# Four-direction selective scan block with gated mixing, then softmax attention

A Trainium2 kernel in raw Bass, and a series of changes to it. Each change is traced through the code, then its result is given.

For each batch the kernel runs four stages over chunks of 512 positions: normalise, project and convolve; scan in four orders; mix with the gate and add the input; then attend over all 4096 positions. Each engine runs its own instruction stream, and `barrier` joins all five between stages, while inside a stage every hand-over is a named semaphore whose counts run on across chunks and batches. Several semaphores are raised once by the vector engine at setup, so that the first waits for a free buffer pass at once. In the last stage the tensor engine interleaves `scores`, `theta`, `top`, `weigh`, `shift` and `output` for neighbouring chunks. PSUM bank 7 is shared in turn by the theta projection, the denominator spread, the two output parts and the shift row.

## The inputs

The reference program's inputs, by name, type and shape:

~~~text
x: float32 [8, 192, 64, 64]
L0_conv_ln_w: float32 [192]
L0_conv_ln_b: float32 [192]
L0_conv_in_proj_w: float32 [384, 192]
L0_conv_conv_w: float32 [192, 1, 3, 3]
L0_conv_conv_b: float32 [192]
L0_conv_x_proj_w: float32 [4, 20, 192]
L0_conv_dt_proj_w: float32 [4, 192, 12]
L0_conv_dt_proj_b: float32 [4, 192]
L0_conv_A_log: float32 [4, 192, 4]
L0_conv_Ds: float32 [4, 192]
L0_conv_out_norm_w: float32 [192]
L0_conv_out_norm_b: float32 [192]
L0_conv_out_proj_w: float32 [192, 192]
L1_conv_g_w: float32 [96, 192]
L1_conv_g_b: float32 [96]
L1_conv_theta_w: float32 [96, 192]
L1_conv_theta_b: float32 [96]
L1_conv_phi_w: float32 [96, 192]
L1_conv_phi_b: float32 [96]
L1_conv_W_w: float32 [192, 96]
L1_conv_W_b: float32 [192]
~~~

## The kernel

This version passes the check below. Parts that the changes do not touch are left out, as marked.

~~~python
from contextlib import ExitStack
import numpy as np
import concourse.bass as bass
from concourse import mybir
F32 = mybir.dt.float32
F32R = mybir.dt.float32r
ALU = mybir.AluOpType
ACT = mybir.ActivationFunctionType
AX = mybir.AxisListType
B, C, HH, WW = 8, 192, 64, 64
L = HH * WW
P = 128
R = C - P
NS, RANK, K = 4, 12, 4
O = 96
T = 512
NCH = L // T
RPC = T // WW
NX = RANK + 2 * NS
NT = NS + NS // 2
NP = NT // 2
LO = 32
PW = WW + 2
G = K * NCH
MT = L // P
MP = MT // 2
ALOG_MAX = 85.0
V_LNW, V_LNB, V_CB, V_DS, V_ONW, V_ONB, V_WB = 0, 2, 4, 6, 14, 16, 18
V_A, V_TAP, V_TB, V_PB, NV = 20, 44, 62, 63, 64
def build(nc, nb, x, vec, w_in, w_x, w_dt, sel, fold, ident, w_out, w_att, gb, w_w, out):
# ... lines 31 to 33 left out
    with ctx:
        def sb(name, shape, dt=F32, where=ctx):
            return where.enter_context(nc.sbuf_tensor(name, shape, dt))
        def sem(name):
            return ctx.enter_context(nc.semaphore(name))
        pad0 = sb("pad0", [P, PW * PW])
        pad1 = sb("pad1", [P, PW * PW])
        gate = sb("gate", [P, 2, L])
        ux = ExitStack()
# ... lines 43 to 67 left out
        ones = sb("ones", [P, P])
        padi = [pad0[:, :].rearrange("p (h w) -> p h w", w=PW), pad1[:, :].rearrange("p (h w) -> p h w", w=PW)]
        Y = [pad0, pad1]
        def chunk(t, c, order, lo=0, hi=P):
            if order == 0:
                return t[lo:hi, bass.ds(c * T, T)].rearrange("p (a b) -> p a b", b=WW)
            return t[lo:hi, 0:L].rearrange("p (h w) -> p w h", w=WW)[:, bass.ds(c * RPC, RPC), :]
        def flat(ap):
            return ap.rearrange("p (a b) -> p a b", b=WW)
# ... lines 77 to 126 left out
        ps = ctx.enter_context(nc.psum_tensor("ps", [P, 8, T], F32))
        s_load = sem("s_load")
        stage_done = sem("stage_done")
        mark = sem("mark")
        stages = 4
        def barrier(eng, b, n):
            eng.sem_inc(mark, 1)
            eng.drain().then_inc(stage_done, 1)
            eng.wait_ge(stage_done, b * (5 * stages) + (5 * (n + 1) + 5))
            eng.sem_inc(mark, 1)
        S = {n: sem(n) for n in (
            "consts_set", "borders_set", "scan_set", "att_set", "thc_set",
            "x_loaded0", "x_loaded1", "x_free", "mean_ready", "dev_ready", "sq_ready", "var_ready", "rstd_ready",
            "scaled", "norm_ready", "z_ready", "xc_ready", "zs_ready", "gate_ready", "pre_copied", "tap_ready",
            "conv_link", "conv_ready", "cs_ready", "u_ready",
            "xdbl_ready", "xd_ready", "xhi_ready", "xlo_ready", "dtpre_ready", "soft_ready", "res_ready", "sp_ready",
            "dt_ready", "du_ready", "dA_ready", "bbc_ready", "bs_ready", "cbc_ready", "dbu_ready", "scan_link",
            "hc_ready", "summed", "y_added", "zero_h",
            "yt_ready", "mix_link", "gated_ready", "mixed", "x1_ready", "phi_ready", "phf_ready", "phh_ready", "phl_ready",
            "gt_ready", "gth_ready", "gtl_ready",
            "theta_ready", "thf_ready", "thh_ready", "thl_ready", "top_ready", "top_read", "nmx_ready", "shift_ready",
            "thc_ready", "st_ready", "pf_ready", "ph_ready", "pl_ready", "pv_ready", "yraw_ready", "rden_ready",
            "rb_ready", "yn_ready", "wy_ready", "fin_ready", "out_stored")}
        block = ctx.enter_context(nc.Block())
        LOADS = [(vecs[:, :], vec), (win0[:, :], w_in[0:P]), (win1[:, :], w_in[P:C]), (wx0[:, :], w_x[0:P]), (wx1[:, :], w_x[P:2 * P]),
                 (wdt[:, :], w_dt), (foldw[:, :], fold), (eye[:, :], ident), (wo0[:, :], w_out[0:P]), (wo1[:, :], w_out[P:C]),
                 (wa0[:, :], w_att[0:P]), (wa1[:, :], w_att[P:C]), (gbr[:, :], gb), (ww[:, :], w_w), (gate[0:64, 0, 0:12 * P], sel)]
        NL = 16 * len(LOADS)
        def run_chunks(eng, b, body):
            def place(k, n):
                return n if k < 2 else NCH - 1 - n
# ... lines 158 to 186 left out
        def run_attend(eng, attend):
            attend(0, 0, False, True)
            with eng.Fori(0, (NCH - 2) // 2) as cc:
                for e in range(2):
                    attend(cc * 2 + (1 + e), (1 + e) % 2, True, True)
            attend(NCH - 1, 1, True, False)
        TOPS = [0] + [1] * 10 + [2] * 3 + [0] * 2
        FIRST_TOP = [sum(TOPS[:m]) for m in range(MP)]
        assert sum(TOPS) == MP
        LAG = 2
        RB_AT, WY_AT, WR_AT = 4, 7, 9
        @block.sync
        def _(sp):
            for dst, src in LOADS:
                sp.dma_start(dst, src).then_inc(s_load, 16)
            sp.wait_ge(s_load, NL)
            barrier(sp, 0, -1)
            with sp.Fori(0, nb) as b:
                def loads(n):
                    with sp.Fori(0, NCH // 2) as cc:
                        for q in range(2):
                            i = (b * 2 + n) * NCH + cc * 2 + q
                            sp.wait_ge(S["x_free"], i + 1)
                            sl = bass.ds((cc * 2 + q) * T, T)
                            sp.dma_start(xa[:, q, :], xr[b, 0:P, sl]).then_inc(S[f"x_loaded{q}"], 16)
                            sp.dma_start(xb[:, q, :], xr[b, P:C, sl]).then_inc(S[f"x_loaded{q}"], 16)
                loads(0)
                barrier(sp, b, 0)
                barrier(sp, b, 1)
                loads(1)
                barrier(sp, b, 2)
                with sp.Fori(0, NCH) as c:
                    sp.wait_ge(S["fin_ready"], (b * NCH + c) * 2 + 4)
                    sl = bass.ds(c * T, T)
                    sp.dma_start(outr[b, 0:P, sl], fa[:, 0, :]).then_inc(S["out_stored"], 16)
                    sp.dma_start(outr[b, P:C, sl], fa[0:R, 1, :]).then_inc(S["out_stored"], 16)
                sp.wait_ge(S["out_stored"], b * (32 * NCH) + (32 * NCH + 32))
                barrier(sp, b, 3)
        @block.tensor
        def _(pe):
            mm = pe.matmul
            barrier(pe, 0, -1)
            def mean_of(bank, a, r, s):
                mm(ps[:, bank, :], avg[:, :], a, start=True, stop=False)
                mm(ps[:, bank, :], avg[0:R, :], r, start=False, stop=True).then_inc(S[s], 1)
            with pe.Fori(0, nb) as b:
                def two(bank, part):
                    w0 = slice(part * P, part * P + P)
                    mm(ps[:, bank, :], win0[:, w0], na[:, :], start=True, stop=False)
                    return mm(ps[:, bank, :], win1[:, w0], nb_[:, :], start=False, stop=True)
                def step(c, par, which):
                    i, j = b * NCH + c, b * NCH + (c + 1)
                    n = (b * 2) * NCH + (c + 1)
                    q = 1 - par
                    if "n" in which:
                        pe.wait_ge(S[f"x_loaded{q}"], (b * 2) * (16 * NCH) + (c + 1 - q) * 16 + 32)
                        mean_of(0, xa[:, q, :], xb[:, q, :], "mean_ready")
                    if "p" in which:
                        pe.wait_ge(S["norm_ready"], i * 2 + 4)
                        pe.wait_ge(S["gate_ready"], i + 1)
                        two(4, 2)
                        two(5, 3).then_inc(S["z_ready"], 1)
                    if "n" in which:
                        pe.wait_ge(S["sq_ready"], n * 2 + 2)
                        mean_of(1, sqa[:, :], sqb[:, :], "var_ready")
                    if "p" in which:
                        pe.wait_ge(S["tap_ready"], i * 2 + 2)
                        two(2, 0)
                        two(3, 1).then_inc(S["xc_ready"], 1)
# ... lines 256 to 294 left out
                            xdbl(nk, ncx, g + 1)
                        if not (last and q == NP - 1):
                            if q == NP - 1:
                                pe.wait_ge(S["xlo_ready"], g + 3)
                            pe.wait_ge(S["bs_ready"], s + 2)
                            spread("B", (q + 1) % NP, par if q < NP - 1 else 1 - par)
                        pe.wait_ge(S["hc_ready"], s + 2)
                        spread("C", q, par)
                        if q > 0:
                            sumstates(q - 1, g, s)
                        if q == 0 and not last:
                            dtproj(nk, g + 1)
                    sumstates(NP - 1, g, g * NP + NP)
                g_0 = b * G
                xdbl(0, 0, g_0)
                dtproj(0, g_0)
                pe.wait_ge(S["xlo_ready"], g_0 + 2)
                spread("B", 0, 0)
                run_chunks(pe, b, body)
                barrier(pe, b, 1)
                def step(c, par, which):
                    i, j = b * NCH + c, b * NCH + (c + 1)
                    n = (b * 2 + 1) * NCH + (c + 1)
                    q = 1 - par
                    if "n" in which:
                        pe.wait_ge(S["yt_ready"], j + 1)
                        mean_of(0, pad0[:, bass.ds((c + 1) * T, T)], yt[:, q, :], "mean_ready")
                    if "p" in which:
                        pe.wait_ge(S["gated_ready"], i * 2 + 4)
                        for bank, lo, hi in ((2, 0, P), (3, P, C)):
                            mm(ps[0:hi - lo, bank, :], wo0[:, lo:hi], oa[:, :], start=True, stop=False)
                            m = mm(ps[0:hi - lo, bank, :], wo1[:, lo:hi], ob[:, :], start=False, stop=True)
                        m.then_inc(S["mixed"], 1)
                    if "n" in which:
                        pe.wait_ge(S["sq_ready"], n * 2 + 2)
                        mean_of(1, sqa[:, :], sqb[:, :], "var_ready")
                    if "p" in which:
                        pe.wait_ge(S["x1_ready"], i * 2 + 2)
                        pe.wait_ge(S["phl_ready"], i + 1)
                        mm(ps[0:O, 4, :], wa0[:, O:2 * O], na[:, :], start=True, stop=False)
                        mm(ps[0:O, 4, :], wa1[:, O:2 * O], nb_[:, :], start=False, stop=True)\
                            .then_inc(S["phi_ready"], 1)
                        pe.wait_ge(S["gtl_ready"], i + 1)
                        for t in range(T // P):
                            dst = ps[:, 5, t * P:t * P + O]
                            mm(dst, na[:, t * P:(t + 1) * P], wa0[:, 2 * O:3 * O], start=True, stop=False)
                            mm(dst, nb_[:, t * P:(t + 1) * P], wa1[:, 2 * O:3 * O], start=False, stop=False)
                            m = mm(dst, ones[0:1, :], gbr[:, :], start=False, stop=True)
                        m.then_inc(S["gt_ready"], 1)
                run_mix(pe, step)
                barrier(pe, b, 2)
                def theta(c, i, before):
                    if before:
                        pe.wait_ge(S["fin_ready"], i * 2 - 2)
                    mm(ps[0:O, 7, :], wa0[:, 0:O], pad0[:, bass.ds(c * T, T)], start=True, stop=False)
                    mm(ps[0:O, 7, :], wa1[:, 0:O], pad1[0:R, bass.ds(c * T, T)], start=False, stop=True)\
                        .then_inc(S["theta_ready"], 1)
                def top(j, i):
                    t, m = j // 4, j % 4
                    if j == 0:
                        pe.wait_ge(S["thh_ready"], i + 1)
                    pe.wait_ge(S["top_read"], i * MP + (j + 1))
                    for e in range(2):
                        mc = (2 * m + e) * T
                        q = mm(ps[:, 5 + e, :], thn[0][:, t * P:(t + 1) * P], phh[0:O, mc:mc + T],
                               start=True, stop=True)
                    q.then_inc(S["top_ready"], 1)
                def shift(i):
                    pe.wait_ge(S["nmx_ready"], i + 1)
                    for t in range(4):
                        q = mm(ps[O:O + 1, 7, t * P:(t + 1) * P], nmx[:, t:t + 1], eye[:, :], start=True, stop=True)
                    q.then_inc(S["shift_ready"], 1)
                def scores(mp, i, par):
                    s = i * MP + mp
                    if mp == 0:
                        pe.wait_ge(S["thc_ready"], i + 1)
                    pe.wait_ge(S["pf_ready"], s + 1)
                    for e in range(2):
                        m = 2 * mp + e
                        dst = ps[:, 2 * (mp % 2) + e, :]
                        kk = phh[:, m * P:(m + 1) * P]
                        mm(dst, kk, thc[par][0][:, :], start=True, stop=False)
                        mm(dst, phl[:, m * P:(m + 1) * P], thc[par][0][:, :], start=False, stop=False)
                        q = mm(dst, kk, thc[par][1][:, :], start=False, stop=True)
                    q.then_inc(S["st_ready"], 1)
                def weigh(mp, i):
                    s = i * MP + mp
                    pe.wait_ge(S["pl_ready"], s + 3)
                    if mp == 0:
                        pe.wait_ge(S["yraw_ready"], i + 1)
                    for e in range(2):
                        m = 2 * mp + e
                        dst = ps[0:O + 1, 4, :]
                        mm(dst, gth[:, m, :], ph[:, mp % 2, e, :], start=(m == 0), stop=False)
                        mm(dst, gtl[:, m, :], ph[:, mp % 2, e, :], start=False, stop=False)
                        q = mm(dst, gth[:, m, :], pl[:, mp % 2, e, :], start=False, stop=(m == MT - 1))
                    q.then_inc(S["pv_ready"], 1)
                def spread_den(i):
                    pe.wait_ge(S["rden_ready"], i + 1)
                    mm(ps[0:O, 7, :], ones[O:O + 1, 0:O], rden[O:O + 1, :], start=True, stop=True)\
                        .then_inc(S["rb_ready"], 1)
                def output(i, part):
                    if part == 0:
                        pe.wait_ge(S["yn_ready"], i + 2)
                    else:
                        pe.wait_ge(S["fin_ready"], i * 2 + 3)
                    lo, hi = ((0, P), (P, C))[part]
                    mm(ps[0:hi - lo, 7, :], ww[:, lo:hi], yn[:, :], start=True, stop=True).then_inc(S["wy_ready"], 1)
                i_0 = b * NCH
                def attend(c, par, before, nxt):
                    i = i_0 + c
                    for mp in range(MP):
                        scores(mp, i, par)
                        if mp == 0 and nxt:
                            theta(c + 1, i + 1, before)
                        if nxt:
                            for j in range(FIRST_TOP[mp], FIRST_TOP[mp] + TOPS[mp]):
                                top(j, i + 1)
                        if mp >= LAG:
                            weigh(mp - LAG, i)
                        elif before:
                            weigh(mp - LAG + MP, i - 1)
                        if before:
                            if mp == RB_AT:
                                if nxt:
                                    pe.wait_ge(S["thf_ready"], i + 2)
                                spread_den(i - 1)
                            if mp == WY_AT:
                                output(i - 1, 0)
                            if mp == WR_AT:
                                output(i - 1, 1)
                        if nxt and mp == MP - 2:
                            if before:
                                pe.wait_ge(S["fin_ready"], i * 2 + 2)
                            shift(i + 1)
                theta(0, i_0, False)
                for j in range(MP):
                    top(j, i_0)
                shift(i_0)
                run_attend(pe, attend)
                last = i_0 + (NCH - 1)
                for mp in range(MP - LAG, MP):
                    weigh(mp, last)
                spread_den(last)
                output(last, 0)
                output(last, 1)
                barrier(pe, b, 3)
        @block.scalar
        def _(act):
            A = act.activation
            act.preload_act_table_set("natural_log_exp_and_others")
            act.wait_ge(s_load, NL)
            A(selr[:, :], gate[0:64, 0, 0:12 * P], ACT.Copy)
            act.wait_ge(S["consts_set"], 1)
            A(negA[:, :], negA[:, :], ACT.Exp).then_inc(S["consts_set"], 1)
            barrier(act, 0, -1)
            with act.Fori(0, nb) as b:
                def squares(n):
                    act.wait_ge(S["dev_ready"], n * 2 + 2)
                    A(sqa[:, :], da[:, :], ACT.Square).then_inc(S["sq_ready"], 1)
                    A(sqb[:, :], db[:, :], ACT.Square).then_inc(S["sq_ready"], 1)
                def deviation(n):
                    act.wait_ge(S["var_ready"], n + 1)
                    A(lnv[:, :], ps[:, 1, :], ACT.Ln, bias=eps[:, :]).then_inc(S["rstd_ready"], 1)
                    act.wait_ge(S["rstd_ready"], n * 2 + 1)
                    A(rstd[:, :], lnv[:, :], ACT.Exp, scale=-0.5).then_inc(S["rstd_ready"], 1)
# ... lines 461 to 466 left out
                def step(c, par, which):
                    i, j = b * NCH + c, b * NCH + (c + 1)
                    n = (b * 2) * NCH + (c + 1)
                    if "n" in which:
                        squares(n)
                    if "u" in which:
                        w = b * NCH + (c - 3)
                        act.wait_ge(S["conv_ready"], w * 2 + 2)
                        act.wait_ge(S["u_ready"], w + 1)
                        sigmoid(cs[:, :, :], u[:, :, bass.ds((c - 3) * T, T)], "cs_ready", w * 3)
                    if "p" in which:
                        act.wait_ge(S["z_ready"], i + 1)
                        act.wait_ge(S["gate_ready"], i + 1)
                        sigmoid(zs[:, :, :], ps[:, 4:6, :], "zs_ready", i * 3)
                    if "n" in which:
                        deviation(n)
                    if "p" in which:
                        act.wait_ge(S["xc_ready"], i + 1)
                        for r in range(2):
                            A(padi[r][:, bass.ds(c * RPC + 1, RPC), 1:1 + WW], flat(ps[:, 2 + r, :]), ACT.Copy)\
                                .then_inc(S["pre_copied"], 1)
                        for r in range(2):
                            A(u[:, r, bass.ds(c * T, T)], ps[:, 2 + r, :], ACT.Identity,
                              bias=vecs[:, V_CB + r:V_CB + r + 1],
                              scale=vecs[:, V_TAP + 9 * r + 4:V_TAP + 9 * r + 5]).then_inc(S["tap_ready"], 1)
                run_project(act, step)
                barrier(act, b, 0)
# ... lines 494 to 534 left out
                def copy_rem(c, q):
                    A(yt[:, q, :], pad1[R:P, bass.ds(c * T, T)], ACT.Copy).then_inc(S["yt_ready"], 1)
                def step(c, par, which):
                    i, j = b * NCH + c, b * NCH + (c + 1)
                    n = (b * 2 + 1) * NCH + (c + 1)
                    if "n" in which:
                        squares(n)
                        deviation(n)
                    if "p" in which:
                        act.wait_ge(S["x1_ready"], i * 2 + 2)
                        A(pad0[:, bass.ds(c * T, T)], na[:, :], ACT.Copy)
                        A(pad1[0:R, bass.ds(c * T, T)], nb_[:, :], ACT.Copy)
                        act.wait_ge(S["phi_ready"], i + 1)
                        A(phf[:, :], ps[0:O, 4, :], ACT.Identity, bias=vecs[0:O, V_PB:V_PB + 1])\
                            .then_inc(S["phf_ready"], 1)
                        act.wait_ge(S["phf_ready"], i + 1)
                        A(phh[0:O, bass.ds(c * T, T)], phf[:, :], ACT.Copy).then_inc(S["phh_ready"], 1)
                        if not isinstance(c, int) or c + 2 < NCH:
                            copy_rem(c + 2, par)
                        act.wait_ge(S["gt_ready"], i + 1)
                        A(gth[:, bass.ds(c * 4, 4), 0:O], ps[:, 5, :].rearrange("p (t n) -> p t n", n=P)[:, :, 0:O],
                          ACT.Copy).then_inc(S["gth_ready"], 1)
                        act.wait_ge(S["phl_ready"], i + 2)
# ... lines 558 to 574 left out
                def read_sum(i):
                    act.wait_ge(S["pv_ready"], i * MP + (MP + 2))
                    act.wait_ge(S["yn_ready"], i + 1)
                    A(yraw[:, :], ps[0:O + 1, 4, :], ACT.Copy).then_inc(S["yraw_ready"], 1)
                i_0 = b * NCH
                def attend(c, par, before, nxt):
                    i = i_0 + c
                    for mp in range(MP):
                        s = i * MP + mp
                        act.wait_ge(S["st_ready"], s + 1)
                        act.wait_ge(S["pl_ready"], s + 1)
                        A(pf[:, mp % 2, :, :], ps[:, 2 * (mp % 2):2 * (mp % 2) + 2, :], ACT.Exp)\
                            .then_inc(S["pf_ready"], 1)
                        if mp == 0 and nxt:
                            split_theta(i + 1)
                        if mp == LAG and before:
                            read_sum(i - 1)
                        act.wait_ge(S["pf_ready"], s + 3)
                        act.wait_ge(S["pv_ready"], s + 1)
                        A(ph[:, mp % 2, :, :], pf[:, mp % 2, :, :], ACT.Copy).then_inc(S["ph_ready"], 1)
                        if mp == MP - 1 and nxt:
                            take_theta(i + 1, 1 - par)
                split_theta(i_0)
                act.wait_ge(S["thc_set"], b * 2 + 2)
                take_theta(i_0, 0)
                run_attend(act, attend)
                read_sum(i_0 + (NCH - 1))
                barrier(act, b, 3)
        @block.gpsimd
        def _(pool):
            pool.wait_ge(s_load, NL)
            pool.memset(avg[:, :], 1.0 / C)
            pool.memset(ones[:, :], 1.0)
            pool.memset(eps[:, :], 1e-5)
            barrier(pool, 0, -1)
            with pool.Fori(0, nb) as b:
                for t in padi:
                    for edge in (t[:, 0:1, :], t[:, PW - 1:PW, :], t[:, 1:PW - 1, 0:1], t[:, 1:PW - 1, PW - 1:PW]):
                        m = pool.memset(edge, 0.0)
                        m.then_inc(S["borders_set"], 1)
                def step(c, par, which):
                    j = b * NCH + (c + 1)
                    if "u" in which:
                        w = b * NCH + (c - 3)
                        pool.wait_ge(S["cs_ready"], w * 3 + 3)
                        sl = bass.ds((c - 3) * T, T)
                        pool.tensor_tensor(u[:, :, sl], u[:, :, sl], cs[:, :, :], ALU.mult).then_inc(S["u_ready"], 1)
                    if "n" in which:
                        pool.wait_ge(S["scaled"], j * 2 + 2)
                        if "p" in which:
                            pool.wait_ge(S["xc_ready"], j)
                        pool.sem_inc(mark, 1)
                        pool.tensor_scalar(na[:, :], da[:, :], vecs[:, V_LNW:V_LNW + 1], vecs[:, V_LNB:V_LNB + 1],
                                           ALU.mult, ALU.add).then_inc(S["norm_ready"], 1)
                        pool.tensor_scalar(nb_[:, :], db[:, :], vecs[0:R, V_LNW + 1:V_LNW + 2],
                                           vecs[0:R, V_LNB + 1:V_LNB + 2], ALU.mult, ALU.add)\
                            .then_inc(S["norm_ready"], 1)
                run_project(pool, step)
                barrier(pool, b, 0)
                def residue(g):
                    pool.wait_ge(S["res_ready"], g * 2 + 2)
                    pool.wait_ge(S["soft_ready"], g * 3 + 3)
                    pool.tensor_tensor(zl[:, :, :], zl[:, :, :], ze[:, :, :], ALU.add).then_inc(S["sp_ready"], 1)
                def times_u(k, c, g):
                    pool.wait_ge(S["dt_ready"], g + 2)
                    pool.wait_ge(S["dbu_ready"], g * NP + 2)
                    for r in range(2):
                        m = pool.tensor_tensor(flat(du[:, r, :]), flat(dt[:, r, :]), chunk(u[:, r], c, k % 2), ALU.mult)
                        m.then_inc(S["du_ready"], 1)
                    pool.wait_ge(S["du_ready"], g * 2 + 2)
                def drive(q, s, slot):
                    pool.wait_ge(S["bs_ready"], s + 2)
                    pool.wait_ge(S["hc_ready"], s + 1)
                    r = 0 if 2 * q < NS else 1
                    pool.tensor_tensor(dbu[:, slot, :, :], bs[:, slot, :, :],
                                       du[:, r:r + 1, :].to_broadcast([P, 2, T]), ALU.mult).then_inc(S["dbu_ready"], 1)
                def body(k, c, par, g, nk, ncx, last):
                    for q in range(NP):
                        s = g * NP + q
                        if q == NP - 1 and not last:
                            times_u(nk, ncx, g + 1)
                        if not (last and q == NP - 1):
                            drive((q + 1) % NP, s + 1, (par * NP + q + 1) % 2)
                        if q == 0 and not last:
                            residue(g + 1)
                g_0 = b * G
                residue(g_0)
                times_u(0, 0, g_0)
                drive(0, g_0 * NP, 0)
                run_chunks(pool, b, body)
                barrier(pool, b, 1)
                barrier(pool, b, 2)
                barrier(pool, b, 3)
        @block.vector
        def _(dve):
            TT, TS, STT = dve.tensor_tensor, dve.tensor_scalar, dve.scalar_tensor_tensor
            dve.wait_ge(s_load, NL)
            TS(negA[:, :], vecs[:, V_A:V_A + K * NT], ALOG_MAX, None, ALU.min).then_inc(S["consts_set"], 1)
            for r in range(2):
                dve.tensor_reduce(dsum[:, r:r + 1], vecs[:, V_DS + 4 * r:V_DS + 4 * r + 4], AX.X, ALU.add)
            dve.wait_ge(S["consts_set"], 2)
            TS(negA[:, :], negA[:, :], -1.0, None, ALU.mult)
            for name, n in (("x_free", 2), ("fin_ready", 2), ("gated_ready", 2), ("norm_ready", 2), ("gate_ready", 1), ("tap_ready", 2), ("u_ready", 1),
                            ("xlo_ready", 1), ("dt_ready", 1), ("hc_ready", 2), ("summed", 4), ("y_added", 1),
                            ("bs_ready", 1), ("dbu_ready", 2), ("dtpre_ready", 1), ("phl_ready", 1), ("gtl_ready", 1),
                            ("top_read", 1), ("pf_ready", 2), ("yraw_ready", 1), ("pv_ready", 2), ("pl_ready", 2),
                            ("yn_ready", 1), ("out_stored", 32)):
                dve.sem_inc(S[name], n)
            barrier(dve, 0, -1)
            def link(ins, name, n):
                ins.then_inc(S[name], 1)
                dve.wait_ge(S[name], n)
            with dve.Fori(0, nb) as b:
                def deviate(n, srca, srcb):
                    dve.wait_ge(S["mean_ready"], n + 1)
                    TT(da[:, :], srca, ps[:, 0, :], ALU.subtract).then_inc(S["dev_ready"], 1)
                    TT(db[:, :], srcb, ps[0:R, 0, :], ALU.subtract).then_inc(S["dev_ready"], 1)
                def convolve(r, c):
                    w = b * NCH + c
                    acc = chunk(u[:, r], c, 0)
                    n = 0
                    for t in range(9):
                        if t == 4:
                            continue
                        dy, dx = t // 3, t % 3
                        src = padi[r][:, bass.ds(c * RPC + dy, RPC), dx:dx + WW]
                        ins = STT(acc, src, vecs[:, V_TAP + 9 * r + t:V_TAP + 9 * r + t + 1], acc, ALU.mult, ALU.add)
                        n += 1
                        if n < 8:
                            link(ins, "conv_link", w * 14 + (r * 7 + n))
                    ins.then_inc(S["conv_ready"], 1)
                def step(c, par, which):
                    i, j = b * NCH + c, b * NCH + (c + 1)
                    n = (b * 2) * NCH + (c + 1)
                    q = 1 - par
                    if "n" in which:
                        dve.wait_ge(S["norm_ready"], j * 2 + 2)
                        deviate(n, xa[:, q, :], xb[:, q, :])
                        dve.wait_ge(S["dev_ready"], n * 2 + 2)
                        dve.sem_inc(S["x_free"], 1)
                    if "c" in which:
                        dve.wait_ge(S["borders_set"], b * 8 + 8)
                        if isinstance(c, int) and c > NCH:
                            dve.wait_ge(S["tap_ready"], (b * NCH + (c - 2)) * 2 + 4)
                        else:
                            dve.wait_ge(S["tap_ready"], (b * NCH + (c - 1)) * 2 + 4)
                        convolve(0, c - 2)
                    if "n" in which:
                        dve.wait_ge(S["rstd_ready"], n * 2 + 2)
                        TT(da[:, :], da[:, :], rstd[:, :], ALU.mult).then_inc(S["scaled"], 1)
                        TT(db[:, :], db[:, :], rstd[0:R, :], ALU.mult).then_inc(S["scaled"], 1)
                    if "p" in which:
                        dve.wait_ge(S["zs_ready"], i * 3 + 3)
                        TT(gate[:, :, bass.ds(c * T, T)], ps[:, 4:6, :], zs[:, :, :], ALU.mult)\
                            .then_inc(S["gate_ready"], 1)
                    if "c" in which:
                        convolve(1, c - 2)
# ... lines 732 to 735 left out
                dve.wait_ge(S["zero_h"], b * (K + 1) + 2)
                dve.sem_inc(S["scan_set"], 1)
                def low_half(par, g):
                    dve.wait_ge(S["xhi_ready"], g + 1)
                    TT(xhl[par][LO:LO + 32, :], ps[LO:LO + 32, 0, :], xhl[par][LO:LO + 32, :].bitcast(F32),
                       ALU.subtract).then_inc(S["xlo_ready"], 1)
                def residue(g):
                    dve.wait_ge(S["soft_ready"], g * 3 + 2)
                    TS(ze[:, :, :], za[:, :, :], 1.0, -1.0, ALU.add, ALU.add).then_inc(S["res_ready"], 1)
                    dve.wait_ge(S["res_ready"], g * 2 + 1)
                    TT(ze[:, :, :], za[:, :, :], ze[:, :, :], ALU.subtract).then_inc(S["res_ready"], 1)
                def softplus(g):
                    dve.wait_ge(S["sp_ready"], g + 1)
                    STT(dt[:, :, :], ps[:, 6:8, :], 0.0, zl[:, :, :], ALU.max, ALU.add).then_inc(S["dt_ready"], 1)
# ... lines 750 to 759 left out
                def times_c(par, q, s):
                    dve.wait_ge(S["scan_link"], s * 2 + 2)
                    dve.wait_ge(S["cbc_ready"], s + 1)
                    dve.wait_ge(S["summed"], s + 4)
                    TT(hc[:, :, :], h[:, par, 2 * q:2 * q + 2, :], ps[:, 4:6, :], ALU.mult).then_inc(S["hc_ready"], 1)
                def add_y(k, c, g):
                    dve.wait_ge(S["summed"], g * NP + (NP + 4))
                    if isinstance(c, int) or k >= 2:
                        dve.sem_inc(mark, 1)
                    for r, (lo, bank) in enumerate(((0, 1), (R, 0))):
                        y = chunk(Y[r], c, k % 2, lo, P)
# ... lines 771 to 776 left out
                def body(k, c, par, g, nk, ncx, last):
                    for q in range(NP):
                        s = g * NP + q
                        scans(k, par, q, s, (par * NP + q) % 2)
                        times_c(par, q, s)
                        if q == 0 and not last:
                            low_half(1 - par, g + 1)
                            residue(g + 1)
                        if q == 1 and not last:
                            dve.wait_ge(S["dA_ready"], g * NT + NT)
                            dve.wait_ge(S["du_ready"], g * 2 + 2)
                            softplus(g + 1)
                    add_y(k, c, g)
                    if nk != k and not last:
                        end = T - 1 if nk < 2 else 0
                        dve.memset(h[:, par, :, end:end + 1], 0.0).then_inc(S["zero_h"], 1)
                        dve.wait_ge(S["zero_h"], b * (K + 1) + (k + 3))
                        dve.sem_inc(mark, 1)
                g_0 = b * G
                low_half(0, g_0)
                residue(g_0)
                softplus(g_0)
                run_chunks(dve, b, body)
                barrier(dve, b, 1)
                for t, v in ((phh[O:O + 1, :], 1.0), (phl[O:O + 1, :], 0.0), (gth[:, :, O:O + 1], 1.0),
                             (gtl[:, :, O:O + 1], 0.0)):
                    dve.memset(t.bitcast(F32), v).then_inc(S["att_set"], 1)
                def step(c, par, which):
                    i, j = b * NCH + c, b * NCH + (c + 1)
                    n = (b * 2 + 1) * NCH + (c + 1)
                    if "n" in which:
                        dve.wait_ge(S["gated_ready"], j * 2 + 2)
                        deviate(n, pad0[:, bass.ds((c + 1) * T, T)], yt[:, 1 - par, :])
                    if "p" in which:
                        dve.wait_ge(S["mixed"], i + 1)
                        dve.wait_ge(S[f"x_loaded{par}"], (b * 2 + 1) * (16 * NCH) + (c - par) * 16 + 32)
                        dve.wait_ge(S["gtl_ready"], i + 1)
                        TT(na[:, :], ps[:, 2, :], xa[:, par, :], ALU.add).then_inc(S["x1_ready"], 1)
                        TT(nb_[:, :], ps[0:R, 3, :], xb[:, par, :], ALU.add).then_inc(S["x1_ready"], 1)
                        dve.wait_ge(S["x1_ready"], i * 2 + 2)
                        dve.sem_inc(S["x_free"], 1)
                    if "n" in which:
                        dve.wait_ge(S["rstd_ready"], n * 2 + 2)
                        at = j * 4
                        link(TT(da[:, :], da[:, :], rstd[:, :], ALU.mult), "mix_link", at + 1)
                        link(TT(db[:, :], db[:, :], rstd[0:R, :], ALU.mult), "mix_link", at + 2)
                        link(TS(da[:, :], da[:, :], vecs[:, V_ONW:V_ONW + 1], vecs[:, V_ONB:V_ONB + 1],
                                ALU.mult, ALU.add), "mix_link", at + 3)
                        link(TS(db[:, :], db[:, :], vecs[0:R, V_ONW + 1:V_ONW + 2], vecs[0:R, V_ONB + 1:V_ONB + 2],
                                ALU.mult, ALU.add), "mix_link", at + 4)
                        sl = bass.ds((c + 1) * T, T)
                        TT(oa[:, :], da[:, :], gate[:, 0, sl], ALU.mult).then_inc(S["gated_ready"], 1)
                        TT(ob[:, :], db[:, :], gate[0:R, 1, sl], ALU.mult).then_inc(S["gated_ready"], 1)
                    if "p" in which:
                        sl = bass.ds(c * T, T)
                        dve.wait_ge(S["phh_ready"], i + 1)
                        TT(phl[0:O, sl], phf[:, :], phh[0:O, sl].bitcast(F32), ALU.subtract)\
                            .then_inc(S["phl_ready"], 1)
                        dve.wait_ge(S["gth_ready"], i + 1)
                        gs = bass.ds(c * 4, 4)
                        TT(gtl[:, gs, 0:O], ps[:, 5, :].rearrange("p (t n) -> p t n", n=P)[:, :, 0:O],
                           gth[:, gs, 0:O].bitcast(F32), ALU.subtract).then_inc(S["gtl_ready"], 1)
                run_mix(dve, step)
                barrier(dve, b, 2)
                def low_theta(i):
                    dve.wait_ge(S["thh_ready"], i + 1)
                    TT(thn[1][:, :], thf[:, :], thn[0][:, :].bitcast(F32), ALU.subtract).then_inc(S["thl_ready"], 1)
                def top(j, i):
                    dve.wait_ge(S["top_ready"], i * MP + (j + 1))
                    dve.tensor_reduce(mx[:, j // 4, j % 4:j % 4 + 1], ps[:, 5:7, :], AX.XY, ALU.max)\
                        .then_inc(S["top_read"], 1)
# ... lines 848 to 852 left out
                def low_exp(mp, s):
                    dve.wait_ge(S["ph_ready"], s + 1)
                    TT(pl[:, mp % 2, :, :], pf[:, mp % 2, :, :], ph[:, mp % 2, :, :].bitcast(F32), ALU.subtract)\
                        .then_inc(S["pl_ready"], 1)
                def invert(i):
                    dve.wait_ge(S["yraw_ready"], i + 2)
                    dve.reciprocal(rden[O:O + 1, :], yraw[O:O + 1, :]).then_inc(S["rden_ready"], 1)
                def divide(i):
                    dve.wait_ge(S["rb_ready"], i + 1)
                    TT(yn[:, :], yraw[0:O, :], ps[0:O, 7, :], ALU.mult).then_inc(S["yn_ready"], 1)
                def finish(c, i, part):
# ... lines 864 to 867 left out
                    STT(fa[0:hi, part, :], ps[0:hi, 7, :], vecs[0:hi, V_WB + part:V_WB + part + 1],
                        (pad0, pad1)[part][0:hi, bass.ds(c * T, T)], ALU.add, ALU.add).then_inc(S["fin_ready"], 1)
                i_0 = b * NCH
                def attend(c, par, before, nxt):
                    i = i_0 + c
                    for mp in range(MP):
                        if mp == 1 and nxt:
                            low_theta(i + 1)
                        if nxt:
                            for j in range(FIRST_TOP[mp], FIRST_TOP[mp] + TOPS[mp]):
                                top(j, i + 1)
                            if mp > 0 and FIRST_TOP[mp] == MP and FIRST_TOP[mp - 1] < MP:
                                negate(i + 1)
                        low_exp(mp, i * MP + mp)
                        if before:
                            if mp == LAG:
                                invert(i - 1)
                            if mp == RB_AT:
                                divide(i - 1)
                            if mp == WY_AT:
                                finish(c - 1, i - 1, 0)
                            if mp == WR_AT:
                                finish(c - 1, i - 1, 1)
# ... lines 891 to 903 left out
def kernel(x, L0_conv_ln_w, L0_conv_ln_b, L0_conv_in_proj_w, L0_conv_conv_w, L0_conv_conv_b, L0_conv_x_proj_w,
# ... lines 905 to 910 left out
    def put(col, v, twice=False):
        v = f(v)
        vec[:, col] = v[:P]
        vec[:, col + 1] = rem2(v)
# ... lines 915 to 953 left out
    aps = [nc.dram_tensor(n, a.shape, F32, kind="ExternalInput").ap() for n, a in arrays.items()]
    res = nc.dram_tensor("out", [_nb, C, HH, WW], F32, kind="ExternalOutput").ap()
# ... lines 956 to 960 left out
~~~

## The check

Each version is built for the chip and then run in the instruction-level simulator with its race detector on. The run must end, and the outputs must be finite and agree with the reference within bounds. A version can fail by a data race (a PSUM bank conflict among them), a semaphore race, a deadlock, NaN or inf, wrong values, a read of memory that it has not written, or a refusal by the build. The simulator fills memory that was never written with NaN and refuses most reads of bytes that still belong to an earlier tile.

## Change 1, to the kernel above

~~~diff
--- before.py
+++ after.py
@@ -404,9 +404,9 @@
                 def attend(c, par, before, nxt):
                     i = i_0 + c
                     for mp in range(MP):
-                        scores(mp, i, par)
                         if mp == 0 and nxt:
                             theta(c + 1, i + 1, before)
+                        scores(mp, i, par)
                         if nxt:
                             for j in range(FIRST_TOP[mp], FIRST_TOP[mp] + TOPS[mp]):
                                 top(j, i + 1)
@@ -623,7 +623,6 @@
                         pool.wait_ge(S["scaled"], j * 2 + 2)
                         if "p" in which:
                             pool.wait_ge(S["xc_ready"], j)
-                        pool.sem_inc(mark, 1)
                         pool.tensor_scalar(na[:, :], da[:, :], vecs[:, V_LNW:V_LNW + 1], vecs[:, V_LNB:V_LNB + 1],
                                            ALU.mult, ALU.add).then_inc(S["norm_ready"], 1)
                         pool.tensor_scalar(nb_[:, :], db[:, :], vecs[0:R, V_LNW + 1:V_LNW + 2],
~~~

The change issues `theta(c + 1, i + 1, before)` ahead of `scores(0, i, par)` on the tensor engine and removes Pool's `sem_inc(mark, 1)` before the `norm_ready` instructions. Two things are to be checked: whether the `fin_ready` count `theta` waits for is reached without any later PE instruction, and whether Pool's write of `na` still follows both the `scaled` and `xc_ready` waits.

`theta(c + 1, i + 1, before)` awaits `fin_ready` at `(i + 1) * 2 - 2`, which is 2i. The semaphore starts at 2 and each chunk adds 2, so 2i is full once chunks through i - 2 are finished. The last of their `output` calls were issued on PE in the preceding `attend`, at `mp` 7 and 9, so the wait needs nothing behind it. For `c` = 1 the start value and earlier batches supply the count. `theta` also no longer stands behind `thc_ready`, but `shift` wrote partition 96 of bank 7 and `theta` writes partitions 0 to 95, which are other quadrants.

Pool awaits `scaled` at `j * 2 + 2`, raised by both scalings of chunk j, and `xc_ready` at `j`, raised on the last of chunk j - 1's products from `na` and `nb_`. The Trainium skill's page "TensorE: Matmul & The Clock Gate" states that matmuls complete in program order, so every read of `na` is over. The removed `pool.sem_inc(mark, 1)` moved no data, and both waits still precede the `tensor_scalar` that writes `na`.

Verdict: it passes the check.

Result: the version passed the check.

## Change 2, on top of change 1

~~~diff
--- before.py
+++ after.py
@@ -404,9 +404,9 @@
                 def attend(c, par, before, nxt):
                     i = i_0 + c
                     for mp in range(MP):
+                        scores(mp, i, par)
                         if mp == 0 and nxt:
                             theta(c + 1, i + 1, before)
-                        scores(mp, i, par)
                         if nxt:
                             for j in range(FIRST_TOP[mp], FIRST_TOP[mp] + TOPS[mp]):
                                 top(j, i + 1)
@@ -609,7 +609,7 @@
             barrier(pool, 0, -1)
             with pool.Fori(0, nb) as b:
                 for t in padi:
-                    for edge in (t[:, 0:1, :], t[:, PW - 1:PW, :], t[:, 1:PW - 1, 0:1], t[:, 1:PW - 1, PW - 1:PW]):
+                    for edge in (t[:, 0:1, :], t[:, PW - 1:PW, :], t[:, :, 0:1], t[:, :, PW - 1:PW]):
                         m = pool.memset(edge, 0.0)
                         m.then_inc(S["borders_set"], 1)
                 def step(c, par, which):
~~~

The change puts `scores` back ahead of `theta` in the tensor engine's `attend` and extends the two column memsets of `padi` over all rows, corners included. Two things are to be checked: whether Pool's memsets may write the same corner elements with no wait between them, and whether `theta`, issued after `scores`, still writes bank 7 only once its earlier readers have finished.

Pool issues four memsets for each tensor of `padi`, and each one only raises `borders_set`; no `wait_ge` stands between them. On `pad0` the first edge, `t[:, 0:1, :]`, writes elements 0 to 65 of each partition. The third edge is now `t[:, :, 0:1]`: 66 elements at a step of 66, beginning with element 0. With rows `1:PW - 1` it began at element 66. Both memsets now write element 0, with program order alone between them.

The Trainium skill's page "GPSIMD Engine Reference" says that completion gates what waits on the semaphore and does not hold back the next Pool instruction. The detector therefore meets two unordered writes of `pad0`'s corner. A chip would not be harmed, because each core serves the same 16 partitions in both memsets and both store 0.0.

`theta` still awaits `fin_ready` at 2i, which covers the last reads of bank 7 by chunk i - 2's `finish`. `scores(0, i, par)` writes banks 0 and 1, so its position does not matter there.

Verdict: it fails with a data race.

Result: the version failed with a data race.

~~~text
RaceCondition: Single-core race (core 0)
WRITE(pad0) without proper synchronization with prior op WRITE(pad0) which is Pool instruction #8, but this WRITE is only synchronized with Pool instructions through #7.
Prior Instruction I-5508 :  PL Memset out=[dt.float32@pad0_set:[[4356, 128], [1, 66]]] mode=Const constant=0  update:S[borders_set]++1
Current Instruction I-5510 :  PL Memset out=[dt.float32@pad0_set:[[4356, 128], [66, 66]]] mode=Const constant=0  update:S[borders_set]++1
~~~

## Change 3, on top of change 1

~~~diff
--- before.py
+++ after.py
@@ -216,7 +216,7 @@
                 loads(1)
                 barrier(sp, b, 2)
                 with sp.Fori(0, NCH) as c:
-                    sp.wait_ge(S["fin_ready"], (b * NCH + c) * 2 + 4)
+                    sp.wait_ge(S["fin_ready"], (b * NCH + c) * 2 + 2)
                     sl = bass.ds(c * T, T)
                     sp.dma_start(outr[b, 0:P, sl], fa[:, 0, :]).then_inc(S["out_stored"], 16)
                     sp.dma_start(outr[b, P:C, sl], fa[0:R, 1, :]).then_inc(S["out_stored"], 16)
@@ -425,7 +425,7 @@
                                 output(i - 1, 1)
                         if nxt and mp == MP - 2:
                             if before:
-                                pe.wait_ge(S["fin_ready"], i * 2 + 2)
+                                pe.wait_ge(S["fin_ready"], i * 2)
                             shift(i + 1)
                 theta(0, i_0, False)
                 for j in range(MP):
~~~

The change lowers by two the `fin_ready` counts awaited by the sync engine's stores and by the tensor engine before `shift(i + 1)`. Two things are to be checked: whether the count the stores await is reached only after both parts of `fa` for chunk `c` are written, and whether `finish` has read bank 7 before `shift` writes row `O` there.

`fin_ready` is raised by 2 at setup, and each of the two `finish` parts of a chunk adds 1. Both parts of chunk `c` are therefore counted at 2c + 4 in the first batch. The lowered wait is 2c + 2, which counts only the chunks before `c`. For `c` = 0 it is 2, and the setup value alone meets it.

Once `barrier(sp, b, 2)` opens, sync issues `sp.dma_start(outr[b, 0:P, sl], fa[:, 0, :])` at once. The `STT` that fills `fa` for chunk 0 stands in DVE's second `attend`, at `mp` 7, behind all sixteen steps of the first. The store reads `fa` while no result has been written there, so it reads bytes that are unwritten or still belong to an earlier tile. Every later store likewise runs one chunk early.

The `shift` place holds. At `mp` 14 `weigh(12, i)` first awaits `pl_ready` 16i + 15, which needs `low_exp` of `mp` 12, and DVE's strict FIFO queue puts that behind both finishes at `mp` 7 and 9.

Verdict: it reads memory that it has not written, or goes out of bounds.

Result: the version read memory that it had not written, or went out of bounds.

~~~text
RuntimeError: Attempt to read data for sbuf tensor fa (id: 65) accessed memory that's potentially conflicting with
  - h (line 36, 
~~~

## Change 4, on top of change 1

~~~diff
--- before.py
+++ after.py
@@ -397,7 +397,7 @@
                     if part == 0:
                         pe.wait_ge(S["yn_ready"], i + 2)
                     else:
-                        pe.wait_ge(S["fin_ready"], i * 2 + 3)
+                        pe.wait_ge(S["fin_ready"], i * 2 + 1)
                     lo, hi = ((0, P), (P, C))[part]
                     mm(ps[0:hi - lo, 7, :], ww[:, lo:hi], yn[:, :], start=True, stop=True).then_inc(S["wy_ready"], 1)
                 i_0 = b * NCH
~~~

The change lowers by two the `fin_ready` count that `output(i, 1)` awaits before its matmul into bank 7. Two things are to be checked: whether part 0 of `finish` for the same chunk has read `ps[:, 7, :]` before part 1 overwrites it, and whether that order also holds after the loop, where `output(last, 0)` and `output(last, 1)` are adjacent.

`fin_ready` starts at 2 and gains 2 per chunk, so it stands at 2i + 2 before part 0 of chunk i is finished. The lowered count 2i + 1 is met by then; only 2i + 3 includes part 0. Other waits must supply the order. In attends with `nxt`, `top(8, i + 1)` at `mp` 9 awaits a reduction that DVE issues at `mp` 8, behind part 0 at `mp` 7.

`attend(NCH - 1, 1, True, False)` issues no tops. In the first batch i is 7 there, and `output(6, 1)` awaits 13 while chunks 0 to 5 have brought the count to 14. `weigh(7, 7)` awaits `pl_ready` 122, which is `low_exp` of `mp` 7, and DVE issues that ahead of `finish(c - 1, i - 1, 0)`. `scores(9, 7, par)` orders PE behind still less of DVE's work. PE may thus write `ps[0:64, 7, :]` while DVE reads bank 7 for chunk 6. The quadrants coincide and hardware does not arbitrate, so a chip can be harmed too.

After the loop, `output(last, 0)` and `output(last, 1)` have the same gap for chunk 7, but chunk 6 meets it earlier.

Verdict: it fails with a data race.

Result: the version failed with a data race.

~~~text
PsumBankConflict: PSUM bank conflict (core 0): PE WRITE(ps) and the earlier DVE READ(ps) both use PSUM bank 7, partitions 0-31, and nothing orders them: the earlier instruction is DVE instruction #1050 and engine PE is only synchronized with DVE instructions through #1049. Two engines may not access one 2048-byte PSUM bank within the same 32-partition quadrant at the same time, reads included and whether or not their bytes overlap (here partitions 0-127 on DVE and 0-63 on PE): the bank is one single-ported RAM per partition and the hardware does not arbitrate. On trn2 the NEFF runs to completion and NRT reports TRAINIUM_NC_ERROR_TYPE_PSUM_COLLISION (NRT_EXEC_COMPLETED_WITH_ERR, code 1004), a colliding read can return corrupted data and a colliding Activation or DVE write is mostly dropped; measured for every pairing of a PE write, an Activation read or write and a DVE read or write in one block, clean across quadrants and across banks. Order the two with a semaphore wait, or put them on different banks. (neuron-cc's scheduler fences such pairs, in a pass concourse does not run; Tile serializes the accesses to each PSUM bank.)
[cut]
~~~

## Change 5, on top of change 1

~~~diff
--- before.py
+++ after.py
@@ -216,7 +216,7 @@
                 loads(1)
                 barrier(sp, b, 2)
                 with sp.Fori(0, NCH) as c:
-                    sp.wait_ge(S["fin_ready"], (b * NCH + c) * 2 + 4)
+                    sp.wait_ge(S["fin_ready"], (b * NCH + c) * 2 + 2)
                     sl = bass.ds(c * T, T)
                     sp.dma_start(outr[b, 0:P, sl], fa[:, 0, :]).then_inc(S["out_stored"], 16)
                     sp.dma_start(outr[b, P:C, sl], fa[0:R, 1, :]).then_inc(S["out_stored"], 16)
@@ -320,7 +320,7 @@
                         pe.wait_ge(S["yt_ready"], j + 1)
                         mean_of(0, pad0[:, bass.ds((c + 1) * T, T)], yt[:, q, :], "mean_ready")
                     if "p" in which:
-                        pe.wait_ge(S["gated_ready"], i * 2 + 4)
+                        pe.wait_ge(S["gated_ready"], i * 2 + 2)
                         for bank, lo, hi in ((2, 0, P), (3, P, C)):
                             mm(ps[0:hi - lo, bank, :], wo0[:, lo:hi], oa[:, :], start=True, stop=False)
                             m = mm(ps[0:hi - lo, bank, :], wo1[:, lo:hi], ob[:, :], start=False, stop=True)
@@ -397,7 +397,7 @@
                     if part == 0:
                         pe.wait_ge(S["yn_ready"], i + 2)
                     else:
-                        pe.wait_ge(S["fin_ready"], i * 2 + 3)
+                        pe.wait_ge(S["fin_ready"], i * 2 + 1)
                     lo, hi = ((0, P), (P, C))[part]
                     mm(ps[0:hi - lo, 7, :], ww[:, lo:hi], yn[:, :], start=True, stop=True).then_inc(S["wy_ready"], 1)
                 i_0 = b * NCH
@@ -425,7 +425,7 @@
                                 output(i - 1, 1)
                         if nxt and mp == MP - 2:
                             if before:
-                                pe.wait_ge(S["fin_ready"], i * 2 + 2)
+                                pe.wait_ge(S["fin_ready"], i * 2)
                             shift(i + 1)
                 theta(0, i_0, False)
                 for j in range(MP):
@@ -673,7 +673,7 @@
                 dve.tensor_reduce(dsum[:, r:r + 1], vecs[:, V_DS + 4 * r:V_DS + 4 * r + 4], AX.X, ALU.add)
             dve.wait_ge(S["consts_set"], 2)
             TS(negA[:, :], negA[:, :], -1.0, None, ALU.mult)
-            for name, n in (("x_free", 2), ("fin_ready", 2), ("gated_ready", 2), ("norm_ready", 2), ("gate_ready", 1), ("tap_ready", 2), ("u_ready", 1),
+            for name, n in (("x_free", 2), ("norm_ready", 2), ("gate_ready", 1), ("tap_ready", 2), ("u_ready", 1),
                             ("xlo_ready", 1), ("dt_ready", 1), ("hc_ready", 2), ("summed", 4), ("y_added", 1),
                             ("bs_ready", 1), ("dbu_ready", 2), ("dtpre_ready", 1), ("phl_ready", 1), ("gtl_ready", 1),
                             ("top_read", 1), ("pf_ready", 2), ("yraw_ready", 1), ("pv_ready", 2), ("pl_ready", 2),
@@ -804,7 +804,6 @@
                     i, j = b * NCH + c, b * NCH + (c + 1)
                     n = (b * 2 + 1) * NCH + (c + 1)
                     if "n" in which:
-                        dve.wait_ge(S["gated_ready"], j * 2 + 2)
                         deviate(n, pad0[:, bass.ds((c + 1) * T, T)], yt[:, 1 - par, :])
                     if "p" in which:
                         dve.wait_ge(S["mixed"], i + 1)
~~~

The change removes the initial increments of `fin_ready` and `gated_ready`, lowers four waits by two and drops the vector engine's `gated_ready` wait before `deviate`. Two things are to be checked: whether the `fin_ready` count in `theta` is reachable from finishes whose `output` precedes it on PE, and whether `da` and `db` have been read for `oa` and `ob` before `deviate` overwrites them.

`theta(c + 1, i + 1, before)` still awaits 2i, but `fin_ready` now starts at 0, so chunks through i - 1 must be finished. At i = 1 it awaits 2, from DVE's finishes of chunk 0 in its second `attend` at `mp` 7 and 9. Ahead of them DVE's `low_exp(0, 16)` needs `ph_ready` 17, ACT needs `st_ready` 17 for it, and `scores(0, 1, par)` raises that behind `theta` on PE. The circle closes, a deadlock in the last stage.

An earlier fault lies in the mix stage, ahead of `barrier(dve, b, 2)`. `TT(oa[:, :], da[:, :], gate[:, 0, sl], ALU.mult)` reads `da` for chunk 0 and raises `gated_ready`. Chunk 1's `deviate` then writes `da` after awaiting only `mean_ready`, which PE raises from `pad0` and `yt`, not from `oa`. The dropped wait was the one that counted the read. The overwrite of `da` is unordered and is met first. A chip's strict FIFO vector queue, with `ob`'s instruction between, would likely keep the read ahead; the detector's rule is what breaks.

Verdict: it fails with a data race.

Result: the version failed with a data race.

~~~text
RaceCondition: Single-core race (core 0)
WRITE(da) without proper synchronization with prior op READ(da) which is DVE instruction #668, but this WRITE is only synchronized with DVE instructions through #667.
Prior Instruction I-8921 : DVE TensorTensor wait:S[mix_link]>=R[DVE_tmp_8918] out=[dt.float32@oa_set:[[512, 128], [1, 512]]] in=[dt.float32@da_set:[[512, 128], [1, 512]], dt.float32@gate_set:[[8192, 128], [1, 512]]] op=AluOpType.mult  update:S[gated_ready]++1
Current Instruction I-8926 : DVE TensorTensor wait:S[mean_ready]>=R[DVE_tmp_8923] out=[dt.float32@da_set:[[512, 128], [1, 512]]] in=[dt.float32@pad0_set+512:[[4356, 128], [1, 512]], dt.float32@ps_set:[[4096, 128], [1, 512]]] op=AluOpType.subtract  update:S[dev_ready]++1
~~~

## Change 6, on top of change 1

~~~diff
--- before.py
+++ after.py
@@ -320,7 +320,7 @@
                         pe.wait_ge(S["yt_ready"], j + 1)
                         mean_of(0, pad0[:, bass.ds((c + 1) * T, T)], yt[:, q, :], "mean_ready")
                     if "p" in which:
-                        pe.wait_ge(S["gated_ready"], i * 2 + 4)
+                        pe.wait_ge(S["gated_ready"], i * 2 + 2)
                         for bank, lo, hi in ((2, 0, P), (3, P, C)):
                             mm(ps[0:hi - lo, bank, :], wo0[:, lo:hi], oa[:, :], start=True, stop=False)
                             m = mm(ps[0:hi - lo, bank, :], wo1[:, lo:hi], ob[:, :], start=False, stop=True)
@@ -404,9 +404,9 @@
                 def attend(c, par, before, nxt):
                     i = i_0 + c
                     for mp in range(MP):
+                        scores(mp, i, par)
                         if mp == 0 and nxt:
                             theta(c + 1, i + 1, before)
-                        scores(mp, i, par)
                         if nxt:
                             for j in range(FIRST_TOP[mp], FIRST_TOP[mp] + TOPS[mp]):
                                 top(j, i + 1)
~~~

The change lowers by two the `gated_ready` count awaited before the `mixed` matmuls and puts `scores` back ahead of `theta` in `attend`. Two things are to be checked: whether the count `i * 2 + 2` is reached only after `oa` and `ob` of chunk `i` are written, and whether `theta`, issued after `scores`, writes bank 7 only when its earlier contents have been read.

`gated_ready` is raised by 2 at setup, and the vector engine adds 1 for `oa` and 1 for `ob` of each chunk. Chunk i is therefore complete at `i * 2 + 4`. The lowered wait `i * 2 + 2` counts only chunks through i - 1, and for chunk 0 of the first batch the setup value 2 already meets it.

PE then runs the `wo0` matmuls, which read `oa` for banks 2 and 3, while DVE may still be working through its `mix_link` chain toward `TT(oa[:, :], da[:, :], gate[:, 0, sl], ALU.mult)`. That write comes after `rstd_ready`, which traces back to PE's variance matmul for chunk 0. The `mixed` matmuls stand behind that matmul on PE, so the wait says nothing of them. PE's read of `oa` and DVE's write of it have no order in either direction, and a chip could mix values that are not chunk 0's.

The other place holds: `theta` awaits `fin_ready` 2i, covering chunk i - 2's reads of bank 7, and `scores` at `mp` 0 writes banks 0 and 1.

Verdict: it fails with a data race.

Result: the version failed with a data race.

~~~text
RaceCondition: Single-core race (core 0)
WRITE(oa) without proper synchronization with prior op READ(oa) which is PE instruction #809, but this WRITE is only synchronized with PE instructions through #804.
Prior Instruction I-1527 :  PE Matmult out=[dt.float32@ps_set+1536:[[4096, 64], [1, 512]]] in=[dt.float32@oa_set:[[512, 128], [1, 512]], dt.float32@wo0_set+128:[[192, 128], [1, 64]]] start_tensor_calc=True stop_tensor_calc=False tile_size=(128, 64) tile_position=(0, 0) 
Current Instruction I-8928 : DVE TensorTensor wait:S[mix_link]>=R[DVE_tmp_8925] out=[dt.float32@oa_set:[[512, 128], [1, 512]]] in=[dt.float32@da_set:[[512, 128], [1, 512]], dt.float32@gate_set:[[8192, 128], [1, 512]]] op=AluOpType.mult  update:S[gated_ready]++1
~~~

## Change 7, to the kernel above

~~~diff
--- before.py
+++ after.py
@@ -425,7 +425,7 @@
                                 output(i - 1, 1)
                         if nxt and mp == MP - 2:
                             if before:
-                                pe.wait_ge(S["fin_ready"], i * 2 + 2)
+                                pe.wait_ge(S["fin_ready"], i * 2)
                             shift(i + 1)
                 theta(0, i_0, False)
                 for j in range(MP):
~~~

The change lowers by two the `fin_ready` count that the tensor engine awaits before `shift(i + 1)` in `attend`. Two things are to be checked: whether both `finish` parts of chunk `i - 1` have read bank 7 before `shift` writes row `O` there, and whether the `pl_ready` count that `weigh` awaits at `mp == MP - 2` is reached only after those reads.

`fin_ready` starts at 2, so part 0 of chunk i - 1 brings it to 2i + 1 and part 1 to 2i + 2. The lowered wait of 2i covers only chunks through i - 2. Part 0 is covered elsewhere: at `mp` 9 PE's `output(i - 1, 1)` awaits `(i - 1) * 2 + 3`, which is 2i + 1, so that read of bank 7 is over before `shift(i + 1)` at `mp` 14. That wait does not count part 1.

At `mp` 14 `weigh(12, i)` stands ahead of `shift` and awaits `pl_ready` at 16i + 12 + 3. That semaphore also starts at 2, so 16i + 13 `low_exp` instructions must be complete, the last being chunk i's at `mp` 12. DVE issues `finish(c - 1, i - 1, 1)` at `mp` 9, ahead of the `low_exp` of `mp` 10, 11 and 12. The Trainium skill's page "PSUM — Partial Sum Buffer" calls VectorE's queue strict FIFO and says an engine-attached increment fires on completion. Part 1's read therefore precedes the count, and `shift` writes row `O` after both reads.

Verdict: it passes the check.

Result: the version passed the check.
